# A change to a kernel

A Trainium2 kernel in raw Bass. Each change is traced through the code before it is run; then its result is given, and at the end why.

## The inputs

From the reference program:

~~~python
kernel_name = 'mk_prb_d1_jaxref_r8_866db7'
~~~

The reference program's inputs, by name, type and shape:

~~~text
L0_attn_x: float32 [8, 512, 128]
L0_attn_w_qkv: float32 [128, 3072]
L0_attn_w_out: float32 [1024, 128]
L0_attn_b_out: float32 [128]
L0_attn_logit_scale: float32 [16, 1, 1]
L0_ffn_Wqkv: float32 [6, 128, 3072]
L0_ffn_q_scale: float32 [6, 64]
L0_ffn_k_scale: float32 [6, 64]
L0_ffn_Wo: float32 [6, 1024, 128]
L0_ffn_ln_g: float32 [6, 128]
L0_ffn_ln_b: float32 [6, 128]
L0_ffn_W1: float32 [6, 128, 682]
L0_ffn_b1: float32 [6, 682]
L0_ffn_W2: float32 [6, 341, 128]
L0_ffn_b2: float32 [6, 128]
~~~

## The kernel

This version passes the check below. Parts that the changes do not touch are left out, as marked.

~~~python
from contextlib import ExitStack
import numpy as np
import concourse.bass as bass
from concourse import mybir
P = 128
ALU = mybir.AluOpType
ACT = mybir.ActivationFunctionType
F32 = mybir.dt.float32
I32 = mybir.dt.int32
BF16 = mybir.dt.bfloat16
X = mybir.AxisListType.X
DIM = 128
H, DH = 16, 64
PAIRS = H // 2
INNER = H * DH
WIN = 32
KEYS = 2 * WIN
SEQ = 512
NU = SEQ // P
NW = P // WIN
QK_SCALE = 8.0
MAX_LOG_SCALE = float(np.log(1.0 / 0.01))
NORM_FLOOR = 1e-24
EPS = 1e-5
FH = int(DIM * 4 * 2 / 3)
CH = [P, P, FH - 2 * P]
NC = len(CH)
ONES_ROW = 96
NEG = -1e30
RS = 11
RS_POOL = 12
TILES = H * NU
def build(nc, x_in, consts, a_logit, a_bout, a_wqk, a_wv, a_wo, l_wqk, l_wv, l_wo, l_scale, l_w1, l_w2, l_small, out):
    NB = x_in.shape[0]
    L = l_w1.shape[0]
    NBLK = NB * NU
    x_dram = x_in.rearrange("b (k p) d -> p (b k) d", p=P)
    out_dram = out.rearrange("b (k p) d -> b p k d", p=P)
    with ExitStack() as ctx:
        def sb(name, shape, dt=F32):
            return ctx.enter_context(nc.sbuf_tensor(name, shape, dt))
        credits = {}
        def sem(name, credit=0):
            s = ctx.enter_context(nc.semaphore(name))
            credits[name] = (s, credit)
            return s
        def at(name, n):
            return n + credits[name][1]
# ... lines 49 to 51 left out
        xsT = sb("xsT", [P, WIN + SEQ + 1])
        xdup = sb("xdup", [P, NW, 2, KEYS])
        xw = sb("xw", [P, NU, NW, DIM])
        qk = sb("qk", [P, 2 * INNER])
        sq = sb("sq", [P, 2 * INNER])
        t12 = sb("t12", [P, 4 * INNER])
# ... lines 58 to 74 left out
        onesd = sb("onesd", [P, P])
        ss = sb("ss", [P, 2 * H])
        c15 = sb("c15", [P, 2 * H])
        rn = sb("rn", [P, 2 * H])
        rt = sb("rt", [P, 2 * H])
# ... lines 80 to 84 left out
        st = sb("st", [P, NU, 6])
        agg = sb("agg", [P, NU, 2])
# ... lines 87 to 91 left out
        arn = sb("arn", [P, 2, 2 * H])
        art = sb("art", [P, 2, 2 * H])
        amx = sb("amx", [P, 4])
        anm = sb("anm", [P, 4])
        aden = sb("aden", [P, 4])
        ardn = sb("ardn", [P, 4])
        w1 = sb("w1", [P, 2 * FH])
        w1s = sb("w1s", [P, 2 * FH])
        w2 = sb("w2", [P, NC, DIM])
        sm = sb("sm", [P, 2 + 2 * NC])
        b1s = sb("b1s", [P, 2 * NC])
        fh = sb("fh", [P, 2, NC, SEQ])
        ident = cst[:, 0:P]
# ... lines 105 to 111 left out
        yA = y[:].rearrange("p h c -> p (h c)")
        xnb = pn[:, 0:SEQ]
        xnn = qT[:].rearrange("p h c -> p (h c)")[:, 0:SEQ]
        qkA, sqA = (qk[:], t1), (sq[:], t2)
        qnA = (qn[:], xw[:].rearrange("p u w d -> p (u w d)"))
        xnT = xsT[:, WIN:WIN + SEQ]
        fin = qk[:, 0:SEQ]
        fT = qk[:, SEQ:2 * SEQ]
        fdg = qk[:, 2 * SEQ:3 * SEQ]
        fd = sq[:, 0:SEQ]
        fsq = sq[:, SEQ:2 * SEQ]
        fxn = sq[:, 2 * SEQ:3 * SEQ]
        fg = t12[:, 0:2 * SEQ].rearrange("p (s c) -> p s c", s=2)
        ps = ctx.enter_context(nc.psum_tensor("ps", [P, 8 * 512], F32))
        def bank(n, w=1):
            return ps[:, 512 * n:512 * (n + w)]
        pool0, pool1, pool2, pool3 = bank(0, 2), bank(2, 2), bank(4, 2), bank(6, 2)
        ps_out, ps_x = bank(6), bank(7)
        ps_o = ps[:, 0:DIM]
# ... lines 131 to 210 left out
        l_y1sb = sem("l_y1sb", 2)
        l_o = sem("l_o", 1)
        l_x = sem("l_x", 1)
        f_w = sem("f_w")
        f_b = sem("f_b")
        f_bs = sem("f_bs")
        f_in = sem("f_in")
        f_xt = sem("f_xt", 1)
        f_T = sem("f_T")
        f_mu = sem("f_mu")
        f_d = sem("f_d")
        f_sq = sem("f_sq")
        f_var = sem("f_var")
        f_dg = sem("f_dg")
        f_bc = sem("f_bc")
        f_xn = sem("f_xn", 1)
        f_u = sem("f_u", 1)
        f_g = sem("f_g")
        f_h = sem("f_h", 2)
        f_o = sem("f_o", 2)
        f_x = sem("f_x", 2)
        s_fin = sem("s_fin")
        s_out = sem("s_out")
        def keys(odd, u):
            rows = slice(odd * DH, (odd + 1) * DH)
            return (kpad[rows].rearrange("p (a s) c -> p a s c", s=2)[:, :, odd, WIN + u * P:WIN + (u + 1) * P],
                    pool2[rows].rearrange("p (h c) -> p h c", h=PAIRS))
        DEPTH = 5
        def layer_blocks(eng, l, turn, after_first=None):
            g0 = l * NBLK
            for c in range(-DEPTH, 0):
                turn(g0, 0, c, NBLK)
                if c == -DEPTH and after_first:
                    after_first()
            whole = NB - 2
            with eng.Fori(0, whole) as b:
                for c in range(NU):
                    turn(g0 + b * NU, b * NU, c, NBLK)
            for b in range(whole, NB):
                for c in range(NU):
                    turn(g0 + b * NU, b * NU, c, (NB - b) * NU)
        def stages(c, left):
            return [0 <= c + k < left for k in range(DEPTH + 1)]
        def slot(h):
            return h % 2 * PAIRS + h // 2
        def heads(ap, n):
            return ap.rearrange("p (h d) -> p h d", h=n)
        def newton(pool, done, count, root, half, tmp):
            for step in range(RS_POOL):
                to, a, b, op = ((tmp, root, root, ALU.mult), (tmp, tmp, half, ALU.mult),
                                (tmp, c15[:], tmp, ALU.subtract), (root, root, tmp, ALU.mult))[step % 4]
                if step:
                    pool.wait_ge(done, count * RS_POOL + step)
                nc.gpsimd.tensor_tensor(to, a, b, op).then_inc(done, 1)
        def rsqrt(src, dst, tmp, calls, pre, const):
            steps = [0]
            def link(ins):
                steps[0] += 1
                ins.then_inc(s_rs, 1)
                if steps[0] < RS:
                    nc.vector.wait_ge(s_rs, calls * RS + steps[0])
            link(nc.vector.tensor_scalar(src[1], src[0], const, None, pre))
            v = src[1]
            link(nc.vector.tensor_scalar(dst.bitcast(I32), v.bitcast(I32), -0.5, float(0x5F3759DF), ALU.mult, ALU.add))
            for _ in range(3):
                link(nc.vector.scalar_tensor_tensor(out=tmp, in0=dst, scalar=-0.5, in1=dst, op0=ALU.mult, op1=ALU.mult))
                link(nc.vector.tensor_tensor(tmp, tmp, v, ALU.mult))
                link(nc.vector.scalar_tensor_tensor(out=dst, in0=tmp, scalar=1.5, in1=dst, op0=ALU.add, op1=ALU.mult))
        block = ctx.enter_context(nc.Block())
        @block.sync
        def _(sp):
            for s, credit in credits.values():
                if credit:
                    sp.sem_inc(s, credit)
            sp.dma_start(cst[:], consts[:, 0:P + 2 * KEYS]).then_inc(s_ld, 16)
            sp.dma_start(sc[:], a_logit.partition_broadcast(P)).then_inc(s_ld, 16)
            sp.dma_start(boutb[:], a_bout.partition_broadcast(P)).then_inc(s_ld, 16)
            sp.dma_start(tab[:].rearrange("p a b c d -> p (a b c d)"), consts[:, P + 2 * KEYS:]).then_inc(s_ld, 16)
            for b in range(NB):
                sp.dma_start(acc[:, b * SEQ:(b + 1) * SEQ].rearrange("p (k d) -> p k d", k=NU),
                             x_dram[:, b * NU:(b + 1) * NU, :]).then_inc(s_ld, 16)
            def attention_weights(wqk_dram, wv_dram, wo_dram):
                sp.dma_start(wqk[:], wqk_dram).then_inc(s_wa, 16)
                sp.dma_start(wv[:].rearrange("p h d -> p (h d)"), wv_dram).then_inc(s_wa, 16)
                sp.dma_start(wo[:].rearrange("p h d -> p (h d)"), wo_dram).then_inc(s_wa, 16)
            def layer_row(ap, l):
                return ap[bass.ds(l, 1)].rearrange("a p n -> (a p) n")
            def layer_attention_weights(l):
                attention_weights(layer_row(l_wqk, l), layer_row(l_wv, l), layer_row(l_wo, l))
            def ffn_weights(l):
                sp.dma_start(w1[:], layer_row(l_w1, l)).then_inc(s_wf, 16)
                sp.dma_start(w2[:].rearrange("p c d -> p (c d)"), layer_row(l_w2, l)).then_inc(s_wf, 16)
                sp.dma_start(sm[:], layer_row(l_small, l)).then_inc(s_wf, 16)
                sp.dma_start(qks[:].rearrange("p a d -> p (a d)"),
                             l_scale[bass.ds(l, 1)].rearrange("a n -> (a n)").partition_broadcast(P)).then_inc(s_wqs, 16)
            attention_weights(a_wqk, a_wv, a_wo)
            ffn_weights(0)
            sp.wait_ge(a_pj, 2 * NBLK)
            sp.wait_ge(s_m, 1)
            layer_attention_weights(0)
            if L > 1:
                with sp.Fori(1, L) as l:
                    sp.wait_ge(l_pk, at("l_pk", l * NBLK))
                    layer_attention_weights(l)
                    sp.wait_ge(f_x, at("f_x", l * NB))
                    ffn_weights(l)
            with sp.Fori(0, NB) as b:
                sp.wait_ge(s_fin, b + 1)
                sp.dma_start(out_dram[bass.ds(b, 1)].rearrange("b p k d -> p (b k) d"),
                             x[:, bass.ds(b * SEQ, SEQ)].rearrange("p (k d) -> p k d", k=NU)).then_inc(s_out, 16)
            sp.wait_ge(s_out, 16 * NB)
        @block.gpsimd
        def _(pool):
            nc.gpsimd.memset(onesd[:], 1.0 / DIM).then_inc(s_avg, 1)
            nc.gpsimd.memset(c15[:], 1.5).then_inc(s_avg, 1)
            pool.wait_ge(s_avg, 2)
            with pool.Fori(0, NB) as b:
                pool.wait_ge(a_xn, b + 1)
                nc.gpsimd.tensor_copy(x[:, bass.ds(b * SEQ, SEQ)], xnn).then_inc(a_xcp, 1)
                for u in range(NU):
                    g = b * NU + u
                    pool.wait_ge(a_gs, g + 1)
                    newton(pool, a_rs, g, arn[:, u % 2], ass[:, u % 2], art[:, u % 2])
            pool.wait_ge(a_acc, at("a_acc", NB))
            nc.gpsimd.memset(xsT[:], 0.0).then_inc(s_zero, 1)
            nc.gpsimd.memset(kpad[:], 0.0).then_inc(s_zero, 1)
            def turn(g, lb, c, left):
                has = stages(c, left)
                if has[3]:
                    n = c + 3
                    pool.wait_ge(l_rq, at("l_rq", g + (n + 1)))
                    nc.gpsimd.tensor_tensor(t1[:, 0:INNER], t1[:, 0:INNER], t2[:, 0:INNER], ALU.add).then_inc(l_rotq, 1)
                if has[1]:
                    n = c + 1
                    pool.wait_ge(l_rd, g + (n + 1))
                    pool.wait_ge(l_pt, at("l_pt", g + n))
                    nc.gpsimd.tensor_tensor(heads(pn[:], H), heads(es[:], H),
                                            rden[:].unsqueeze(2).to_broadcast([P, H, KEYS]), ALU.mult).then_inc(l_p, 1)
                if has[3]:
                    n = c + 3
                    pool.wait_ge(l_rk, at("l_rk", g + (n + 1)))
                    nc.gpsimd.tensor_tensor(t1[:, INNER:2 * INNER], t1[:, INNER:2 * INNER], t2[:, INNER:2 * INNER],
                                            ALU.add).then_inc(l_rotk, 1)
                    pool.wait_ge(l_gs, g + (n + 1))
                    newton(pool, l_rs, g + n, rn[:], ss[:], rt[:])
            with pool.Fori(0, L) as l:
                layer_blocks(pool, l, turn)
        @block.scalar
        def _(act):
            act.wait_ge(s_ld, 16 * (4 + NB))
            act.activation(identb[:], ident, ACT.Copy).then_inc(s_mask, 1)
            for m in range(2):
                act.activation(mask[:, m], cst[:, P + m * KEYS:P + (m + 1) * KEYS].unsqueeze(1)
                               .to_broadcast([P, H // 2, KEYS]), ACT.Copy).then_inc(s_mask, 1)
            act.wait_ge(s_sc, 1)
            act.activation(sc[:], sc[:], ACT.Exp).then_inc(s_sc, 1)
            act.wait_ge(s_sc, 2)
            def copy_tokens(b):
                act.wait_ge(a_xt, b + 1)
                act.activation(xnT, ps_x, ACT.Copy).then_inc(a_xtsb, 1)
# ... lines 371 to 415 left out
            def windows(u):
                a = xsT[:, u * P:u * P + KEYS]
                return bass.AP(a.tensor, a.offset, [list(a.ap[0]), [WIN, NW], [1, KEYS]])
            def copy_y(odd, src):
                return act.activation(y[:].rearrange("p (a s) (w q) -> p s w a q", s=2, w=NW)[:, odd],
                                      src.rearrange("p (w a q) -> p w a q", w=NW, a=PAIRS), ACT.Copy)
            def turn(g, lb, c, left):
# ... lines 423 to 428 left out
                if has[2]:
                    n = c + 2
                    act.wait_ge(l_tq, g + (n + 1))
                    act.wait_ge(l_s, at("l_s", g + n))
                    act.activation(qT[:].rearrange("p h c -> p (h c)"), pool0, ACT.Copy).then_inc(l_qT, 1)
                    act.wait_ge(l_tk, at("l_tk", g + (n + 1)))
                    act.activation(*keys(0, n % NU), ACT.Copy)
                    act.activation(*keys(1, n % NU), ACT.Copy).then_inc(l_kT, 1)
                if has[5]:
                    n = c + 5
                    act.wait_ge(l_xt, at("l_xt", g + (n - 1)))
                    act.activation(xin[:, n % 2], x[:, bass.ds((lb + n) * DIM, DIM)], ACT.Copy).then_inc(l_xin, 1)
                if has[1]:
                    n = c + 1
                    act.wait_ge(l_pt, at("l_pt", g + (n + 1)))
                    act.wait_ge(l_y, at("l_y", g + n))
                    act.activation(pT[:].rearrange("p h c -> p (h c)"), pool2, ACT.Copy).then_inc(l_pT, 1)
                if has[4]:
                    n = c + 4
                    act.wait_ge(l_xw, at("l_xw", g + (n + 1)))
                    act.wait_ge(l_y, at("l_y", g + (n - 3)))
                    act.activation(xw[:, n % NU].rearrange("p w d -> p (w d)"), ps_x, ACT.Copy).then_inc(l_xwsb, 1)
                if has[5]:
                    n = c + 5
# ... lines 453 to 456 left out
                    act.activation(xsT[DH:P, WIN + 1 + u * P:WIN + 1 + (u + 1) * P], ps_x[DH:P, 0:P],
                                   ACT.Copy).then_inc(l_xsT, 1)
                    act.wait_ge(l_xsT, g + (n + 1))
                    act.wait_ge(l_xw, at("l_xw", g + n))
# ... lines 461 to 469 left out
                if has[4]:
                    n = c + 4
                    act.wait_ge(l_pq, g + (n + 1))
                    act.wait_ge(l_ss, at("l_ss", g + n))
                    act.activation(sq[:, 0:INNER], pool3, ACT.Square).then_inc(l_sqq, 1)
                if has[2]:
                    n = c + 2
                    act.wait_ge(l_sub, at("l_sub", g + (n + 1)))
                    act.activation(es[:], es[:], ACT.Exp, scale=QK_SCALE).then_inc(l_e, 1)
            def ffn_in(n, b):
                act.wait_ge(f_xt, at("f_xt", n))
                act.activation(fin, x[:, bass.ds(b * SEQ, SEQ)], ACT.Copy).then_inc(f_in, 1)
            def ffn_copy(n):
                act.wait_ge(f_xt, at("f_xt", n + 1))
                act.activation(fT[0:DH, :], bank(0)[0:DH, :], ACT.Copy)
                act.activation(fT[DH:P, 1:SEQ], bank(0)[DH:P, 0:SEQ - 1], ACT.Copy).then_inc(f_T, 1)
            def ffn_square(n):
                act.wait_ge(f_d, n + 1)
                act.activation(fsq, fd, ACT.Square).then_inc(f_sq, 1)
            def ffn_gelu(n, c):
                act.wait_ge(f_u, at("f_u", n * NC + (c + 1)))
                act.wait_ge(f_h, at("f_h", n * NC + (c - 1)))
                act.activation(fg[0:CH[c], c % 2], bank((5, 7, 5)[c])[0:CH[c], :], ACT.Gelu,
                               bias=b1s[0:CH[c], NC + c:NC + c + 1]).then_inc(f_g, 1)
            act.wait_ge(s_zero, 2)
            act.wait_ge(a_xcp, at("a_xcp", NB))
            with act.Fori(0, L) as l:
                act.wait_ge(f_x, at("f_x", l * NB))
                layer_blocks(act, l, turn)
                act.wait_ge(l_x, at("l_x", l * NBLK + NU))
                ffn_in(l * NB, 0)
                act.wait_ge(f_xt, at("f_xt", l * NB + 1))
                act.activation(fT[DH:P, 0:1], xsT[DH:P, 0:1], ACT.Copy)
                ffn_copy(l * NB)
                act.wait_ge(l_x, at("l_x", (l + 1) * NBLK))
                ffn_in(l * NB + 1, 1)
                ffn_square(l * NB)
                ffn_copy(l * NB + 1)
                ffn_in(l * NB + 2, 2)
                act.wait_ge(f_bs, l + 1)
                def ffn_turn(n, b, ahead):
                    ffn_gelu(n, 0)
                    if ahead >= 1:
                        ffn_square(n + 1)
                    ffn_gelu(n, 1)
                    ffn_gelu(n, 2)
                    if ahead >= 2:
                        ffn_copy(n + 2)
                    if ahead >= 3:
                        ffn_in(n + 3, b + 3)
                with act.Fori(0, NB - 3) as b:
                    ffn_turn(l * NB + b, b, 3)
                for ahead in (2, 1, 0):
                    ffn_turn(l * NB + (NB - 1 - ahead), NB - 1 - ahead, ahead)
        @block.vector
        def _(dve):
            def fold(n):
                dve.wait_ge(s_m, n + 1)
                nc.vector.tensor_copy(mh[:].rearrange("p h d -> p (h d)"), bank(2, 4)).then_inc(s_msb, 1)
            dve.wait_ge(s_ld, 16 * (4 + NB))
            nc.vector.tensor_scalar(sc[:], sc[:], MAX_LOG_SCALE, None, ALU.min).then_inc(s_sc, 1)
            nc.vector.memset(fh[DH:P, :, NC - 1], 0.0).then_inc(s_row, 1)
            dve.wait_ge(s_row, 1)
            nc.vector.memset(fh[ONES_ROW:ONES_ROW + 1, :, NC - 1], 1.0).then_inc(s_row, 1)
            fold(0)
            dve.wait_ge(s_sc, 2)
            with dve.Fori(0, NB) as b:
                for u in range(NU):
                    if u == 0:
                        dve.wait_ge(a_mvc, at("a_mvc", b))
                    stat = nc.vector.bn_stats(st[:, u], acc[:, bass.ds(b * SEQ + u * P, P)])
                stat.then_inc(a_st, 1)
                dve.wait_ge(a_st, b + 1)
                nc.vector.memset(rt[:, 0:NU], 0.0)
                for u in range(NU):
                    stat = nc.vector.bn_aggr(agg[:, u], st[:, u])
                stat.then_inc(a_mv, 1)
                dve.wait_ge(a_mv, at("a_mv", b + 1))
                nc.vector.tensor_copy(mv[:, bass.ds(b * NU, NU)], agg[:]).then_inc(a_mvc, 1)
            dve.wait_ge(a_mvc, at("a_mvc", NB))
            rsqrt((mv[:, :, 1], av[:]), rstd[:], artmp[:], 0, ALU.add, EPS)
            dve.wait_ge(s_rs, RS)
            def normalize_tokens(b):
                tokens = acc[:, bass.ds(b * SEQ, SEQ)]
                dve.wait_ge(a_xcp, at("a_xcp", b))
                nc.vector.tensor_tensor(heads(xnn, NU), heads(tokens, NU),
                                        mv[:, bass.ds(b * NU, NU), 0:1].to_broadcast([P, NU, DIM]), ALU.subtract).then_inc(a_dev, 1)
                dve.wait_ge(a_dev, b + 1)
                nc.vector.tensor_tensor(heads(xnn, NU), heads(xnn, NU),
                                        rstd[:, bass.ds(b * NU, NU)].unsqueeze(2).to_broadcast([P, NU, DIM]),
                                        ALU.mult).then_inc(a_xn, 1)
            def attend(b, more):
                tokens = acc[:, bass.ds(b * SEQ, SEQ)]
                def norms(u):
                    g = b * NU + u
                    half = ass[:, u % 2]
                    dve.wait_ge(a_sq, g + 1)
                    nc.vector.tensor_reduce(half, heads(sqA[u % 2], 2 * H), X, ALU.add).then_inc(a_ss, 1)
                    dve.wait_ge(a_ss, g + 1)
                    nc.vector.tensor_scalar(half, half, NORM_FLOOR, 0.5, ALU.max, ALU.mult).then_inc(a_fl, 1)
                    dve.wait_ge(a_fl, g + 1)
                    nc.vector.tensor_scalar(arn[:, u % 2].bitcast(I32), half.bitcast(I32), -0.5,
                                            float(0x5F3759DF - (1 << 22)), ALU.mult, ALU.add).then_inc(a_gs, 1)
                def normalize(u):
                    g, v = b * NU + u, u % 2
                    dve.wait_ge(a_rs, (g + 1) * RS_POOL)
                    dve.wait_ge(a_t, at("a_t", (g - 1) * 2))
                    nc.vector.tensor_tensor(heads(qnA[v], 2 * H), heads(qkA[v], 2 * H),
                                            arn[:, v].unsqueeze(2).to_broadcast([P, 2 * H, DH]), ALU.mult).then_inc(a_qn, 1)
# ... lines 579 to 609 left out
            FIRST = 1
            def scale_tables(l):
                dve.wait_ge(s_wqs, (l + 1) * 16)
                nc.vector.tensor_tensor(tabl[:, 0].rearrange("p b c d -> p b (c d)"), tab[:, 0].rearrange("p b c d -> p b (c d)"),
                                        qks[:].rearrange("p c d -> p (c d)").unsqueeze(1).to_broadcast([P, NU, 2 * DH]),
                                        ALU.mult)
                for lo, hi in ((0, DH // 2), (DH // 2, 0)):
                    t = nc.vector.tensor_tensor(tabl[:, 1, :, :, lo:lo + DH // 2], tab[:, 1, :, :, lo:lo + DH // 2],
                                                qks[:, :, hi:hi + DH // 2].unsqueeze(1).to_broadcast([P, NU, 2, DH // 2]),
                                                ALU.mult)
                t.then_inc(s_tab, 1)
                dve.wait_ge(s_tab, l + 1)
# ... lines 622 to 631 left out
            def turn(g, lb, c, left):
# ... lines 633 to 639 left out
                if has[3]:
# ... lines 641 to 644 left out
                    rotate(1, n, pool1, l_rk)
                    nc.vector.tensor_reduce(ss[:], heads(sq[:], 2 * H), X, ALU.add).then_inc(l_ss, 1)
                    dve.wait_ge(l_ss, at("l_ss", g + (n + 1)))
                    nc.vector.tensor_scalar(ss[:], ss[:], NORM_FLOOR, 0.5, ALU.max, ALU.mult).then_inc(l_fl, 1)
                    dve.wait_ge(l_fl, g + (n + 1))
                    nc.vector.tensor_scalar(rn[:].bitcast(I32), ss[:].bitcast(I32), -0.5, float(0x5F3759DF - (1 << 22)),
                                            ALU.mult, ALU.add).then_inc(l_gs, 1)
                if has[0]:
                    n = c
                    dve.wait_ge(l_o, at("l_o", g + (n + 1)))
                    xb = x[:, bass.ds((lb + n) * DIM, DIM)]
                    nc.vector.tensor_tensor(xb, xb, ps_o, ALU.add).then_inc(l_x, 1)
                if has[2]:
                    n = c + 2
# ... lines 659 to 662 left out
                    nc.vector.tensor_tensor(heads(es[:], H), heads(pool1, H),
                                            mx[:].unsqueeze(2).to_broadcast([P, H, KEYS]), ALU.subtract).then_inc(l_sub, 1)
                if has[3]:
                    n = c + 3
# ... lines 667 to 670 left out
                    nc.vector.tensor_tensor(heads(qn[:], 2 * H), heads(t1, 2 * H),
                                            rn[:].unsqueeze(2).to_broadcast([P, 2 * H, DH]), ALU.mult).then_inc(l_qn, 1)
                if has[4]:
                    n = c + 4
# ... lines 675 to 678 left out
            def ffn_bias(l):
                dve.wait_ge(s_wf, (l + 1) * 48)
                nc.vector.tensor_scalar(w1s[:], w1[:], sm[:, 0:1], None, ALU.mult).then_inc(f_w, 1)
                dve.wait_ge(f_b, l + 1)
                for half in range(2):
                    c0 = half * NC
                    nc.vector.tensor_tensor(b1s[:, c0:c0 + NC - 1], sm[:, 2 + c0:1 + c0 + NC], bank(1)[:, c0:c0 + NC - 1], ALU.add)
                    last = nc.vector.tensor_tensor(b1s[0:CH[-1], c0 + NC - 1:c0 + NC], sm[0:CH[-1], 1 + c0 + NC:2 + c0 + NC],
                                                   bank(1)[0:CH[-1], c0 + NC - 1:c0 + NC], ALU.add)
                last.then_inc(f_bs, 1)
                dve.wait_ge(f_bs, l + 1)
            def ffn_deviation(n):
                dve.wait_ge(f_mu, n + 1)
                dve.wait_ge(f_xn, at("f_xn", n))
                nc.vector.tensor_tensor(fd, fT, bank(1), ALU.subtract).then_inc(f_d, 1)
            def ffn_rstd(n):
                dve.wait_ge(f_var, n + 1)
                rsqrt((bank(2)[:, 0:NU], ss[:, 0:NU]), rn[:, 0:NU], rt[:, 0:NU], n + FIRST, ALU.add, EPS)
                dve.wait_ge(s_rs, (n + (FIRST + 1)) * RS)
                for k in range(NU):
                    dg = nc.vector.tensor_scalar(fdg[:, k * P:(k + 1) * P], ident, rn[:, k:k + 1], float(DIM),
                                                 ALU.mult, ALU.mult)
                dg.then_inc(f_dg, 1)
            def ffn_norm(n):
                dve.wait_ge(f_bc, n + 1)
                dve.wait_ge(f_u, at("f_u", n * NC))
                nc.vector.tensor_tensor(fxn, fd, bank(3), ALU.mult).then_inc(f_xn, 1)
            def ffn_gate(n, parity, c):
                dve.wait_ge(f_g, n * NC + (c + 1))
                if c == 0:
                    dve.wait_ge(f_o, at("f_o", n - 1))
                nc.vector.scalar_tensor_tensor(out=fh[0:CH[c], parity, c], in0=bank((4, 6, 4)[c])[0:CH[c], :],
                                               scalar=b1s[0:CH[c], c:c + 1], in1=fg[0:CH[c], c % 2],
                                               op0=ALU.add, op1=ALU.mult).then_inc(f_h, 1)
            def ffn_add(n, b):
                dve.wait_ge(f_o, at("f_o", n + 1))
                xb = x[:, bass.ds(b * SEQ, SEQ)]
                nc.vector.tensor_tensor(xb, xb, bank(6), ALU.add).then_inc(f_x, 1)
            with dve.Fori(0, L) as l:
                fold(l + 1)
                scale_tables(l)
                layer_blocks(dve, l, turn)
                n0 = l * NB
                ffn_bias(l)
                ffn_deviation(n0)
                ffn_rstd(n0)
                ffn_norm(n0)
                def ffn_turn(b, parity, first=False, last=False):
                    n = l * NB + b
                    if not last:
                        ffn_deviation(n + 1)
                    ffn_gate(n, parity, 0)
                    ffn_gate(n, parity, 1)
                    if not last:
                        ffn_rstd(n + 1)
                    ffn_gate(n, parity, 2)
                    if not last:
                        ffn_norm(n + 1)
                    if not first:
                        ffn_add(n - 1, b - 1)
                ffn_turn(0, 0, first=True)
                with dve.Fori(0, NB // 2 - 1) as pair:
                    ffn_turn(pair * 2 + 1, 1)
                    ffn_turn(pair * 2 + 2, 0)
                ffn_turn(NB - 1, 1, last=True)
                ffn_add(l * NB + (NB - 1), NB - 1)
            dve.wait_ge(f_x, at("f_x", L * NB))
            with dve.Fori(0, NB) as b:
                xb = x[:, bass.ds(b * SEQ, SEQ)]
                nc.vector.tensor_tensor(xb, xb, acc[:, bass.ds(b * SEQ, SEQ)], ALU.add).then_inc(s_fin, 1)
        @block.tensor
        def _(pe):
            def fold(n):
                pe.wait_ge(s_wa, (n + 1) * 48)
                for h in range(H):
                    rows = slice(h % 2 * DH, (h % 2 + 1) * DH)
                    to = slot(h)
                    m = nc.tensor.matmul(bank(2 + to // 4)[:, to % 4 * DIM:(to % 4 + 1) * DIM], wv[rows, h // 2], wo[rows, h // 2],
                                         start=True, stop=True)
                m.then_inc(s_m, 1)
            def project(src, i, pool):
                for s in range(2):
                    m = nc.tensor.matmul(pool[:, s * 512:(s + 1) * 512], src,
                                         wqk[:, i * INNER + s * 512:i * INNER + (s + 1) * 512], start=True, stop=True)
                return m
            def transposes(i, pool, src):
                for a in range(PAIRS):
                    t = nc.tensor.transpose(pool[:, a * P:(a + 1) * P], src[:, i * INNER + a * P:i * INNER + (a + 1) * P], ident)
                return t
# ... lines 768 to 773 left out
            def transpose_tokens(b):
                pe.wait_ge(a_xn, b + 1)
                for u in range(NU):
                    t = nc.tensor.transpose(ps_x[:, u * P:(u + 1) * P], xnn[:, u * P:(u + 1) * P], ident)
                t.then_inc(a_xt, 1)
            def attend(b, more):
                pe.wait_ge(a_xtsb, b + 1)
                for u in range(NU + 2):
# ... lines 782 to 793 left out
                def scores(n):
                    h, qb = n // NU, n % NU
                    rows = slice(h % 2 * DH, (h % 2 + 1) * DH)
                    if n >= 3:
                        pe.wait_ge(a_e, b * TILES + (n - 2))
                    nc.tensor.matmul(bank(sbank[n % 3]), qTA[rows, h // 2, qb * P:(qb + 1) * P], kTA[rows, h // 2, :],
                                     start=True, stop=True).then_inc(a_s, 1)
# ... lines 801 to 836 left out
            def turn(g, lb, c, left):
# ... lines 838 to 894 left out
                if has[5]:
                    n = c + 5
                    pe.wait_ge(l_xin, g + (n + 1))
                    pe.wait_ge(l_xwsb, at("l_xwsb", g + n))
                    nc.tensor.transpose(ps_x[:, 0:P], xin[:, n % 2], ident).then_inc(l_xt, 1)
                if has[1]:
                    n = c + 1
                    pe.wait_ge(l_pT, g + (n + 1))
                    pe.wait_ge(l_xwsb, at("l_xwsb", g + (n + 1)))
                    pe.wait_ge(l_x, at("l_x", g + n))
                    windows_times(n, (pool2, pool0)).then_inc(l_y, 1)
                if has[4]:
# ... lines 907 to 920 left out
            def windows_times(n, pools):
                for w in range(NW):
                    for odd in range(2):
                        rows = slice(odd * KEYS, (odd + 1) * KEYS)
                        m = nc.tensor.matmul(pools[odd][:, w * PAIRS * WIN:(w + 1) * PAIRS * WIN], xw[rows, n % NU, w],
                                             pT[rows, :, w * WIN:(w + 1) * WIN], start=True, stop=True)
                return m
            def ffn_transpose(n):
                pe.wait_ge(f_in, n + 1)
                for k in range(NU):
                    t = nc.tensor.transpose(bank(0)[:, k * P:(k + 1) * P], fin[:, k * P:(k + 1) * P], ident)
                t.then_inc(f_xt, 1)
            def ffn_mean(n):
                pe.wait_ge(f_T, n + 1)
                nc.tensor.matmul(bank(1), onesd[:], fT, start=True, stop=True).then_inc(f_mu, 1)
            def ffn_variance(n):
                pe.wait_ge(f_sq, n + 1)
                for k in range(NU):
                    m = nc.tensor.matmul(bank(2)[:, k:k + 1], fsq[:, k * P:(k + 1) * P], onesd[:, 0:1], start=True, stop=True)
                m.then_inc(f_var, 1)
            def ffn_spread(n):
                pe.wait_ge(f_dg, n + 1)
                nc.tensor.matmul(bank(3), onesd[:], fdg, start=True, stop=True).then_inc(f_bc, 1)
            def ffn_up(n, c):
                if c == 0:
                    pe.wait_ge(f_xn, at("f_xn", n + 1))
                elif c == 1:
                    pe.wait_ge(f_x, at("f_x", n - 1))
                else:
                    pe.wait_ge(f_h, at("f_h", n * NC + 1))
                for half in range(2):
                    m = nc.tensor.matmul(bank((4, 6, 4)[c] + half)[0:CH[c], :],
                                         w1s[:, half * FH + c * P:half * FH + c * P + CH[c]], fxn, start=True, stop=True)
                m.then_inc(f_u, 1)
            def ffn_down(n, parity, done):
                pe.wait_ge(f_h, at("f_h", done))
                for k in range(NU):
                    for c in range(NC):
                        rows = P if c < NC - 1 else ONES_ROW + 1
                        m = nc.tensor.matmul(bank(6)[:, k * DIM:(k + 1) * DIM], fh[0:rows, parity, c, k * P:(k + 1) * P],
                                             w2[0:rows, c], start=(c == 0), stop=(c == NC - 1))
                m.then_inc(f_o, 1)
            with pe.Fori(0, L) as l:
                fold(l + 1)
                layer_blocks(pe, l, turn, after_first=lambda: pe.wait_ge(s_msb, l + 2))
                pe.wait_ge(l_x, at("l_x", (l + 1) * NBLK))
                ffn_transpose(l * NB)
                pe.wait_ge(s_wf, (l + 1) * 48)
                pe.wait_ge(f_w, l + 1)
                for half in range(2):
                    for c in range(NC):
                        col = half * NC + c
                        m = nc.tensor.matmul(bank(1)[0:CH[c], col:col + 1],
                                             w1[:, half * FH + c * P:half * FH + c * P + CH[c]], sm[:, 1:2], start=True, stop=True)
                m.then_inc(f_b, 1)
                pe.wait_ge(f_bs, l + 1)
                ffn_mean(l * NB)
                ffn_transpose(l * NB + 1)
                ffn_variance(l * NB)
                ffn_spread(l * NB)
                def ffn_turn(b, parity, ahead, first=False):
                    n = l * NB + b
                    ffn_up(n, 0)
                    if ahead >= 1:
                        ffn_mean(n + 1)
                    ffn_up(n, 1)
                    if ahead >= 1:
                        ffn_variance(n + 1)
                    ffn_up(n, 2)
                    if ahead >= 2:
                        ffn_transpose(n + 2)
                    if not first:
                        ffn_down(n - 1, 1 - parity, n * NC + 2)
                    if ahead >= 1:
                        ffn_spread(n + 1)
                ffn_turn(0, 0, 2, first=True)
                with pe.Fori(0, NB // 2 - 2) as pair:
                    ffn_turn(pair * 2 + 1, 1, 2)
                    ffn_turn(pair * 2 + 2, 0, 2)
                ffn_turn(NB - 3, 1, 2)
                ffn_turn(NB - 2, 0, 1)
                ffn_turn(NB - 1, 1, 0)
                pe.wait_ge(f_x, at("f_x", l * NB + (NB - 1)))
                ffn_down(l * NB + (NB - 1), 1, (l + 1) * NB * NC)
def constants():
    q = np.arange(P)[:, None]
    key = np.arange(KEYS)[None, :]
    inside = (q % WIN <= key) & (key <= q % WIN + WIN)
    first = inside & ((q >= WIN) | (key >= WIN))
    masks = [np.where(m, 0.0, NEG) for m in (first, inside)]
    half = np.arange(0, DH, 2, dtype=np.float32)
    inv_freq = (np.float32(1.0) / np.float32(10000.0) ** (half / np.float32(DH))).astype(np.float32)
    t = np.arange(SEQ, dtype=np.float32)
    freqs = t[:, None] * inv_freq[None, :]
    freqs = np.concatenate([freqs, freqs], -1)
    base = (half + np.float32(0.4 * DH)) / np.float32(1.4 * DH)
    scale = base[None, :] ** ((t - SEQ // 2) / np.float32(WIN // 2))[:, None]
    scale = np.concatenate([scale, scale], -1)
    sign = np.where(np.arange(DH) < DH // 2, -1.0, 1.0)
    cos, sin = np.cos(freqs), np.sin(freqs) * sign
    tables = np.stack([np.stack([cos * scale, cos / scale], 1), np.stack([sin * scale, sin / scale], 1)])
    tables = tables.reshape(2, NU, P, 2, DH).transpose(2, 0, 1, 3, 4).reshape(P, -1)
    return np.ascontiguousarray(np.concatenate([np.eye(P)] + masks + [tables], 1).astype(np.float32))
def pairs_of_heads(w):
    lead = w.shape[:-2]
    n = w.shape[-1]
    w = w.reshape(*lead, PAIRS, P, n)
    return np.ascontiguousarray(np.moveaxis(w, -3, -2)).reshape(*lead, P, PAIRS * n)
def kernel(**inputs):
# ... lines 1030 to 1034 left out
    L = wqkv.shape[0]
# ... lines 1036 to 1042 left out
    for half in range(2):
# ... lines 1044 to 1064 left out
    aps = {k: nc.dram_tensor(f"in_{k}", v.shape, F32, kind="ExternalInput").ap() for k, v in arrays.items()}
    out = nc.dram_tensor("out_0_dram", x_in.shape, F32, kind="ExternalOutput").ap()
# ... lines 1067 to 1070 left out
~~~

## The check

Each version is built for the chip and then run in the instruction-level simulator with its race detector on. The run must end, and the outputs must be finite and agree with the reference within bounds. A version can fail by a data race, a semaphore race, a deadlock, NaN or inf, wrong values, a read of memory that it has not written, or a refusal by the build. The simulator fills memory that was never written with NaN and refuses most reads of bytes that still belong to an earlier tile.

## Change 1, to the kernel above

~~~diff
--- before.py
+++ after.py
@@ -95,6 +95,7 @@
         anm = sb("anm", [P, 4])
         aden = sb("aden", [P, 4])
         ardn = sb("ardn", [P, 4])
+        xsh = sb("xsh", [P, 2, NU, DIM])
         w1 = sb("w1", [P, 2 * FH])
         w1s = sb("w1s", [P, 2 * FH])
         w2 = sb("w2", [P, NC, DIM])
@@ -115,13 +116,9 @@
         qkA, sqA = (qk[:], t1), (sq[:], t2)
         qnA = (qn[:], xw[:].rearrange("p u w d -> p (u w d)"))
         xnT = xsT[:, WIN:WIN + SEQ]
-        fin = qk[:, 0:SEQ]
-        fT = qk[:, SEQ:2 * SEQ]
-        fdg = qk[:, 2 * SEQ:3 * SEQ]
-        fd = sq[:, 0:SEQ]
-        fsq = sq[:, SEQ:2 * SEQ]
+        fnt = sq[:, 0:SEQ]
         fxn = sq[:, 2 * SEQ:3 * SEQ]
-        fg = t12[:, 0:2 * SEQ].rearrange("p (s c) -> p s c", s=2)
+        fg = t12[:, 0:NC * SEQ].rearrange("p (s c) -> p s c", s=NC)
         ps = ctx.enter_context(nc.psum_tensor("ps", [P, 8 * 512], F32))
         def bank(n, w=1):
             return ps[:, 512 * n:512 * (n + w)]
@@ -214,19 +211,16 @@
         f_w = sem("f_w")
         f_b = sem("f_b")
         f_bs = sem("f_bs")
-        f_in = sem("f_in")
-        f_xt = sem("f_xt", 1)
-        f_T = sem("f_T")
-        f_mu = sem("f_mu")
-        f_d = sem("f_d")
-        f_sq = sem("f_sq")
-        f_var = sem("f_var")
-        f_dg = sem("f_dg")
-        f_bc = sem("f_bc")
+        f_zero = sem("f_zero")
+        f_ld = sem("f_ld")
+        f_st = sem("f_st")
+        f_mv = sem("f_mv")
         f_xn = sem("f_xn", 1)
+        f_xt = sem("f_xt")
+        f_T = sem("f_T", 1)
         f_u = sem("f_u", 1)
         f_g = sem("f_g")
-        f_h = sem("f_h", 2)
+        f_h = sem("f_h", 3)
         f_o = sem("f_o", 2)
         f_x = sem("f_x", 2)
         s_fin = sem("s_fin")
@@ -308,12 +302,28 @@
             sp.wait_ge(a_pj, 2 * NBLK)
             sp.wait_ge(s_m, 1)
             layer_attention_weights(0)
+            def shifted_tokens(l):
+                def load(b, slot):
+                    rows = x[:, bass.ds(b * SEQ, SEQ)].rearrange("p (k d) -> p k d", k=NU)
+                    sp.dma_start(xsh[:, slot, :, 0:DH], rows[:, :, 0:DH]).then_inc(f_ld, 16)
+                    sp.dma_start(xsh[1:P, slot, :, DH:DIM], rows[0:P - 1, :, DH:DIM]).then_inc(f_ld, 16)
+                    sp.dma_start(xsh[0:1, slot, 1:NU, DH:DIM], rows[P - 1:P, 0:NU - 1, DH:DIM]).then_inc(f_ld, 16)
+                for b in range(2):
+                    sp.wait_ge(l_x, at("l_x", l * NBLK + (b + 1) * NU))
+                    load(b, b)
+                with sp.Fori(1, NB // 2) as pair:
+                    for slot in range(2):
+                        sp.wait_ge(f_xn, at("f_xn", l * NB + pair * 2 + (slot - 1)))
+                        load(pair * 2 + slot, slot)
+            sp.wait_ge(f_zero, 1)
             if L > 1:
                 with sp.Fori(1, L) as l:
                     sp.wait_ge(l_pk, at("l_pk", l * NBLK))
                     layer_attention_weights(l)
+                    shifted_tokens(l - 1)
                     sp.wait_ge(f_x, at("f_x", l * NB))
                     ffn_weights(l)
+            shifted_tokens(L - 1)
             with sp.Fori(0, NB) as b:
                 sp.wait_ge(s_fin, b + 1)
                 sp.dma_start(out_dram[bass.ds(b, 1)].rearrange("b p k d -> p (b k) d"),
@@ -476,51 +486,30 @@
                     n = c + 2
                     act.wait_ge(l_sub, at("l_sub", g + (n + 1)))
                     act.activation(es[:], es[:], ACT.Exp, scale=QK_SCALE).then_inc(l_e, 1)
-            def ffn_in(n, b):
-                act.wait_ge(f_xt, at("f_xt", n))
-                act.activation(fin, x[:, bass.ds(b * SEQ, SEQ)], ACT.Copy).then_inc(f_in, 1)
             def ffn_copy(n):
-                act.wait_ge(f_xt, at("f_xt", n + 1))
-                act.activation(fT[0:DH, :], bank(0)[0:DH, :], ACT.Copy)
-                act.activation(fT[DH:P, 1:SEQ], bank(0)[DH:P, 0:SEQ - 1], ACT.Copy).then_inc(f_T, 1)
-            def ffn_square(n):
-                act.wait_ge(f_d, n + 1)
-                act.activation(fsq, fd, ACT.Square).then_inc(f_sq, 1)
+                act.wait_ge(f_xt, n + 1)
+                act.activation(fxn, bank(0), ACT.Copy).then_inc(f_T, 1)
             def ffn_gelu(n, c):
                 act.wait_ge(f_u, at("f_u", n * NC + (c + 1)))
-                act.wait_ge(f_h, at("f_h", n * NC + (c - 1)))
-                act.activation(fg[0:CH[c], c % 2], bank((5, 7, 5)[c])[0:CH[c], :], ACT.Gelu,
+                act.wait_ge(f_h, at("f_h", (n - 1) * NC + (c + 1)))
+                act.activation(fg[0:CH[c], c], bank((5, 7, 3)[c])[0:CH[c], :], ACT.Gelu,
                                bias=b1s[0:CH[c], NC + c:NC + c + 1]).then_inc(f_g, 1)
             act.wait_ge(s_zero, 2)
             act.wait_ge(a_xcp, at("a_xcp", NB))
             with act.Fori(0, L) as l:
                 act.wait_ge(f_x, at("f_x", l * NB))
                 layer_blocks(act, l, turn)
-                act.wait_ge(l_x, at("l_x", l * NBLK + NU))
-                ffn_in(l * NB, 0)
-                act.wait_ge(f_xt, at("f_xt", l * NB + 1))
-                act.activation(fT[DH:P, 0:1], xsT[DH:P, 0:1], ACT.Copy)
                 ffn_copy(l * NB)
-                act.wait_ge(l_x, at("l_x", (l + 1) * NBLK))
-                ffn_in(l * NB + 1, 1)
-                ffn_square(l * NB)
-                ffn_copy(l * NB + 1)
-                ffn_in(l * NB + 2, 2)
                 act.wait_ge(f_bs, l + 1)
-                def ffn_turn(n, b, ahead):
+                def ffn_turn(n, more):
                     ffn_gelu(n, 0)
-                    if ahead >= 1:
-                        ffn_square(n + 1)
                     ffn_gelu(n, 1)
                     ffn_gelu(n, 2)
-                    if ahead >= 2:
-                        ffn_copy(n + 2)
-                    if ahead >= 3:
-                        ffn_in(n + 3, b + 3)
-                with act.Fori(0, NB - 3) as b:
-                    ffn_turn(l * NB + b, b, 3)
-                for ahead in (2, 1, 0):
-                    ffn_turn(l * NB + (NB - 1 - ahead), NB - 1 - ahead, ahead)
+                    if more:
+                        ffn_copy(n + 1)
+                with act.Fori(0, NB - 1) as b:
+                    ffn_turn(l * NB + b, True)
+                ffn_turn(l * NB + (NB - 1), False)
         @block.vector
         def _(dve):
             def fold(n):
@@ -528,6 +517,7 @@
                 nc.vector.tensor_copy(mh[:].rearrange("p h d -> p (h d)"), bank(2, 4)).then_inc(s_msb, 1)
             dve.wait_ge(s_ld, 16 * (4 + NB))
             nc.vector.tensor_scalar(sc[:], sc[:], MAX_LOG_SCALE, None, ALU.min).then_inc(s_sc, 1)
+            nc.vector.memset(xsh[0:1, :, 0, DH:DIM], 0.0).then_inc(f_zero, 1)
             nc.vector.memset(fh[DH:P, :, NC - 1], 0.0).then_inc(s_row, 1)
             dve.wait_ge(s_row, 1)
             nc.vector.memset(fh[ONES_ROW:ONES_ROW + 1, :, NC - 1], 1.0).then_inc(s_row, 1)
@@ -687,53 +677,47 @@
                                                    bank(1)[0:CH[-1], c0 + NC - 1:c0 + NC], ALU.add)
                 last.then_inc(f_bs, 1)
                 dve.wait_ge(f_bs, l + 1)
-            def ffn_deviation(n):
-                dve.wait_ge(f_mu, n + 1)
-                dve.wait_ge(f_xn, at("f_xn", n))
-                nc.vector.tensor_tensor(fd, fT, bank(1), ALU.subtract).then_inc(f_d, 1)
-            def ffn_rstd(n):
-                dve.wait_ge(f_var, n + 1)
-                rsqrt((bank(2)[:, 0:NU], ss[:, 0:NU]), rn[:, 0:NU], rt[:, 0:NU], n + FIRST, ALU.add, EPS)
+            def ffn_norm(n, slot):
+                dve.wait_ge(f_ld, (n + 1) * 48)
+                for k in range(NU):
+                    stat = nc.vector.bn_stats(st[:, k], xsh[:, slot, k])
+                stat.then_inc(f_st, 1)
+                dve.wait_ge(f_st, n + 1)
+                nc.vector.memset(rt[:, 0:NU], 0.0)
+                for k in range(NU):
+                    stat = nc.vector.bn_aggr(agg[:, k], st[:, k])
+                stat.then_inc(f_mv, 1)
+                dve.wait_ge(f_mv, n + 1)
+                rsqrt((agg[:, :, 1], ss[:, 0:NU]), rn[:, 0:NU], rt[:, 0:NU], n + FIRST, ALU.add, EPS)
                 dve.wait_ge(s_rs, (n + (FIRST + 1)) * RS)
+                dve.wait_ge(f_T, at("f_T", n))
                 for k in range(NU):
-                    dg = nc.vector.tensor_scalar(fdg[:, k * P:(k + 1) * P], ident, rn[:, k:k + 1], float(DIM),
-                                                 ALU.mult, ALU.mult)
-                dg.then_inc(f_dg, 1)
-            def ffn_norm(n):
-                dve.wait_ge(f_bc, n + 1)
-                dve.wait_ge(f_u, at("f_u", n * NC))
-                nc.vector.tensor_tensor(fxn, fd, bank(3), ALU.mult).then_inc(f_xn, 1)
+                    norm = nc.vector.tensor_scalar(fnt[:, k * P:(k + 1) * P], xsh[:, slot, k], agg[:, k, 0:1], rn[:, k:k + 1],
+                                                   ALU.subtract, ALU.mult)
+                norm.then_inc(f_xn, 1)
             def ffn_gate(n, parity, c):
                 dve.wait_ge(f_g, n * NC + (c + 1))
                 if c == 0:
                     dve.wait_ge(f_o, at("f_o", n - 1))
-                nc.vector.scalar_tensor_tensor(out=fh[0:CH[c], parity, c], in0=bank((4, 6, 4)[c])[0:CH[c], :],
-                                               scalar=b1s[0:CH[c], c:c + 1], in1=fg[0:CH[c], c % 2],
+                nc.vector.scalar_tensor_tensor(out=fh[0:CH[c], parity, c], in0=bank((4, 6, 2)[c])[0:CH[c], :],
+                                               scalar=b1s[0:CH[c], c:c + 1], in1=fg[0:CH[c], c],
                                                op0=ALU.add, op1=ALU.mult).then_inc(f_h, 1)
             def ffn_add(n, b):
                 dve.wait_ge(f_o, at("f_o", n + 1))
                 xb = x[:, bass.ds(b * SEQ, SEQ)]
-                nc.vector.tensor_tensor(xb, xb, bank(6), ALU.add).then_inc(f_x, 1)
+                nc.vector.tensor_tensor(xb, xb, bank(1), ALU.add).then_inc(f_x, 1)
             with dve.Fori(0, L) as l:
                 fold(l + 1)
                 scale_tables(l)
                 layer_blocks(dve, l, turn)
-                n0 = l * NB
+                ffn_norm(l * NB, 0)
                 ffn_bias(l)
-                ffn_deviation(n0)
-                ffn_rstd(n0)
-                ffn_norm(n0)
                 def ffn_turn(b, parity, first=False, last=False):
                     n = l * NB + b
                     if not last:
-                        ffn_deviation(n + 1)
-                    ffn_gate(n, parity, 0)
-                    ffn_gate(n, parity, 1)
-                    if not last:
-                        ffn_rstd(n + 1)
-                    ffn_gate(n, parity, 2)
-                    if not last:
-                        ffn_norm(n + 1)
+                        ffn_norm(n + 1, 1 - parity)
+                    for c in range(NC):
+                        ffn_gate(n, parity, c)
                     if not first:
                         ffn_add(n - 1, b - 1)
                 ffn_turn(0, 0, first=True)
@@ -926,45 +910,31 @@
                                              pT[rows, :, w * WIN:(w + 1) * WIN], start=True, stop=True)
                 return m
             def ffn_transpose(n):
-                pe.wait_ge(f_in, n + 1)
+                pe.wait_ge(f_xn, at("f_xn", n + 1))
                 for k in range(NU):
-                    t = nc.tensor.transpose(bank(0)[:, k * P:(k + 1) * P], fin[:, k * P:(k + 1) * P], ident)
+                    t = nc.tensor.transpose(bank(0)[:, k * P:(k + 1) * P], fnt[:, k * P:(k + 1) * P], ident)
                 t.then_inc(f_xt, 1)
-            def ffn_mean(n):
-                pe.wait_ge(f_T, n + 1)
-                nc.tensor.matmul(bank(1), onesd[:], fT, start=True, stop=True).then_inc(f_mu, 1)
-            def ffn_variance(n):
-                pe.wait_ge(f_sq, n + 1)
-                for k in range(NU):
-                    m = nc.tensor.matmul(bank(2)[:, k:k + 1], fsq[:, k * P:(k + 1) * P], onesd[:, 0:1], start=True, stop=True)
-                m.then_inc(f_var, 1)
-            def ffn_spread(n):
-                pe.wait_ge(f_dg, n + 1)
-                nc.tensor.matmul(bank(3), onesd[:], fdg, start=True, stop=True).then_inc(f_bc, 1)
             def ffn_up(n, c):
                 if c == 0:
-                    pe.wait_ge(f_xn, at("f_xn", n + 1))
-                elif c == 1:
-                    pe.wait_ge(f_x, at("f_x", n - 1))
-                else:
-                    pe.wait_ge(f_h, at("f_h", n * NC + 1))
+                    pe.wait_ge(f_T, at("f_T", n + 1))
+                pe.wait_ge(f_h, at("f_h", (n - 1) * NC + (c + 1)))
                 for half in range(2):
-                    m = nc.tensor.matmul(bank((4, 6, 4)[c] + half)[0:CH[c], :],
+                    m = nc.tensor.matmul(bank((4, 6, 2)[c] + half)[0:CH[c], :],
                                          w1s[:, half * FH + c * P:half * FH + c * P + CH[c]], fxn, start=True, stop=True)
                 m.then_inc(f_u, 1)
             def ffn_down(n, parity, done):
                 pe.wait_ge(f_h, at("f_h", done))
+                pe.wait_ge(f_x, at("f_x", n))
                 for k in range(NU):
                     for c in range(NC):
                         rows = P if c < NC - 1 else ONES_ROW + 1
-                        m = nc.tensor.matmul(bank(6)[:, k * DIM:(k + 1) * DIM], fh[0:rows, parity, c, k * P:(k + 1) * P],
+                        m = nc.tensor.matmul(bank(1)[:, k * DIM:(k + 1) * DIM], fh[0:rows, parity, c, k * P:(k + 1) * P],
                                              w2[0:rows, c], start=(c == 0), stop=(c == NC - 1))
                 m.then_inc(f_o, 1)
             with pe.Fori(0, L) as l:
                 fold(l + 1)
                 layer_blocks(pe, l, turn, after_first=lambda: pe.wait_ge(s_msb, l + 2))
                 pe.wait_ge(l_x, at("l_x", (l + 1) * NBLK))
-                ffn_transpose(l * NB)
                 pe.wait_ge(s_wf, (l + 1) * 48)
                 pe.wait_ge(f_w, l + 1)
                 for half in range(2):
@@ -973,34 +943,21 @@
                         m = nc.tensor.matmul(bank(1)[0:CH[c], col:col + 1],
                                              w1[:, half * FH + c * P:half * FH + c * P + CH[c]], sm[:, 1:2], start=True, stop=True)
                 m.then_inc(f_b, 1)
+                ffn_transpose(l * NB)
                 pe.wait_ge(f_bs, l + 1)
-                ffn_mean(l * NB)
-                ffn_transpose(l * NB + 1)
-                ffn_variance(l * NB)
-                ffn_spread(l * NB)
-                def ffn_turn(b, parity, ahead, first=False):
+                def ffn_turn(b, parity, first=False, last=False):
                     n = l * NB + b
-                    ffn_up(n, 0)
-                    if ahead >= 1:
-                        ffn_mean(n + 1)
-                    ffn_up(n, 1)
-                    if ahead >= 1:
-                        ffn_variance(n + 1)
-                    ffn_up(n, 2)
-                    if ahead >= 2:
-                        ffn_transpose(n + 2)
+                    for c in range(NC):
+                        ffn_up(n, c)
+                    if not last:
+                        ffn_transpose(n + 1)
                     if not first:
-                        ffn_down(n - 1, 1 - parity, n * NC + 2)
-                    if ahead >= 1:
-                        ffn_spread(n + 1)
-                ffn_turn(0, 0, 2, first=True)
-                with pe.Fori(0, NB // 2 - 2) as pair:
-                    ffn_turn(pair * 2 + 1, 1, 2)
-                    ffn_turn(pair * 2 + 2, 0, 2)
-                ffn_turn(NB - 3, 1, 2)
-                ffn_turn(NB - 2, 0, 1)
-                ffn_turn(NB - 1, 1, 0)
-                pe.wait_ge(f_x, at("f_x", l * NB + (NB - 1)))
+                        ffn_down(n - 1, 1 - parity, n * NC)
+                ffn_turn(0, 0, first=True)
+                with pe.Fori(0, NB // 2 - 1) as pair:
+                    ffn_turn(pair * 2 + 1, 1)
+                    ffn_turn(pair * 2 + 2, 0)
+                ffn_turn(NB - 1, 1, last=True)
                 ffn_down(l * NB + (NB - 1), 1, (l + 1) * NB * NC)
 def constants():
     q = np.arange(P)[:, None]
~~~

### Trace

1. Diff, in order.
 - New SBUF `xsh` [128, 2, 4, 128] fp32, 4096 bytes per partition. Growth is small and the declarations are partly left out, so no sum is formed.
 - `fin, fT, fdg, fd, fsq` go. `fnt = sq[:,0:512]` arrives, `fxn` stays at `sq[:,1024:1536]`, and `fg` becomes three slots of `t12`.
 - Nine FFN semaphores go. `f_zero, f_ld, f_st, f_mv` arrive, the credit of `f_xt` goes, `f_T` gets credit 1, `f_h` credit 3.
 - SP: `shifted_tokens` issues three DMAs per batch, x to `xsh`, all on `f_ld`.
 - ACT: one copy, bank 0 to `fxn`; gelu from banks 5, 7, 3.
 - DVE: memset of `xsh` row 0; `ffn_norm` with bn_stats and rsqrt; gates from banks 4, 6, 2; add from bank 1.
 - PE: transpose of `fnt` into bank 0; ups into (4,5), (6,7), (2,3); down into bank 1.

2. Does `xsh` hold the shifted tokens? Channels 0..63 copy straight. Channels 64..127 of partition p take partition p-1 of the same k. Partition 0 takes partition 127 of k-1 for k=1..3, and k=0 is the memset zero, whose bytes no DMA writes. That matches the old `fT` with column 0 taken from `xsT`. The memset is ordered by `sp.wait_ge(f_zero, 1)`. Every byte is defined.

3. Slot reuse of `xsh`. For batch m≥2, SP waits `at("f_xn", l*NB+m-1)` = l*NB+m, with credit 1, so norms 0..m-2 of this layer are done. Slot m%2 was last read by norm m-2. For m=2 that is norm 0. For m=NB-1 it is norm NB-3. The overwrite is safe. In the next layer batch 0 waits on `l_x`, which DVE raises after all old norms. x is changed by `ffn_add(m)` only after norm m waited for its load.

4. Does `dve.wait_ge(f_ld, (n + 1) * 48)` name one set of increments? In `shifted_tokens(0)`, SP waits `l_x` ≥ 1+4, issues A0, B0, C0 (16 each), then waits `l_x` ≥ 1+8 and issues A1, B1, C1. Nothing between these groups waits on `f_ld` or on any consumer of batch 0. With L>1, SP also first waits `l_pk` for the whole layer, so the blocks of batches 0 and 1 are probably long done and six DMAs go out back to back. DVE reaches its wait for 48 only after `layer_blocks`, when up to 96 increments are on their way.

5. Does the issuing queue order them? The Trainium skill's DMA page says that completion is not FIFO per issuing engine, and that a shared semaphore can be filled by the early engine completions of a later DMA. It observed stale partitions and asks for one semaphore per in-flight slot. B0 covers 127 partitions and falls on one engine under that page's rule for k, while A1 spreads over 16. HWDGE posts the remaining 16-k immediately: B0 gives 15 at once, and C0, with slowest non-unit dimension 3, gives 13 at once. A0's 16 plus 15 plus 13 is 44. Four further increments from A1 make 48 while B0's single data engine is still writing. Then `bn_stats(st[:, 0], xsh[:, 0, 0])` reads `xsh[1:128,0,:,64:128]` unfinished. This is not closed by any line.

6. A middle trip: load m=4 needs norm 2 only, while norm 3 waits for 4*48=192 within the layer. Load 3 was issued after norm 1 and may still be in flight, so increments of load 4 can meet 192. The last pair behaves the same. Compare the old multi-DMA waits: `s_ld` is awaited at its full total; `s_wa` at 48 is followed by new loads only after `s_m` ≥ 1; `s_wf` reloads after `f_x`. Each printed count there leaves no later group outstanding. `f_ld` differs.

7. DVE hazards in `ffn_norm`. bn_aggr(n+1) overwrites `agg`, which norm n's tensor_scalars read as pointers. Between them stands `wait_ge(f_st, ...)`, raised by a later DVE instruction in the strict FIFO queue, so the reads are past. The `rt` memset is followed by bn_aggr and the `f_mv` wait before rsqrt writes `rt`. `rn` is read after `s_rs` reaches (n+2)*11. These close.

8. `fnt` and bank 0. Norm n waits `at("f_T", n)` = n+1: copies through n-1 are done, so transpose n-1 is done. Transpose n+1 writes bank 0 after up(n,0) waited for copy n. `fxn` is rewritten by copy n+1 after `f_xt`, which follows ups(n) on PE, and matmuls complete in program order. Good.

9. Banks of the ups. up(n,c) waits f_h ≥ (n-1)*3+c+4, meaning gate(n-1,c) is done. First trip: n=0, c=0 asks for 1, credit 3 covers it. Gelu slots use the same count. Gate (n-1,c) implies its gelu, so banks 5, 7, 3 are free too. Each gate reads one PSUM tensor plus SBUF scalar and input, which is legal.

10. Bank 1. Bias columns are read before `f_bs`, which PE awaits. down(n) waits `f_x` ≥ n+2, n adds done, and all gates of n. `fh` parity reuse waits on `f_o` ≥ n+1, downs through n-2. Fine.

11. Deadlock? DVE norm(0) needs the loads only, then the bias meets PE; PE transposes 0, ACT copies 0. DVE norm(1) needs copy 0. PE ups(0), transpose 1 on norm 1. Turn n: norm(n+1) needs copy n, which needs gelus n-1 but not gates n. Last turn: no norm, gates, add(NB-2), then add(NB-1) after the last down. It runs through. SP's next weights wait `f_x` after its loads; no cycle. Parts of `turn` are left out, and this rests on printed lines.

12. Weighing: arithmetic, banks and buffer reuse hold. The fault is `f_ld`: a threshold of 48 with two load groups unordered, present from the first FFN norm on any schedule where both are issued. It shows as a semaphore race, a wait that different increments can meet; the data race on `xsh` is its consequence and the alternative naming. The values might even come out right in a simulator that finishes DMAs in order, so a pass remains possible if the detector orders one queue.

Verdict before the run: it fails with a semaphore race (chance of passing: 21 in 100).

### Result

The version failed with a semaphore race.

~~~text
SemaphoreRace: DVE (I-4867) waits for semaphore $186 f_ld >= 48, which can be met by SP (I-140) (incremented it to 16), SP (I-141) (incremented it to 32), SP (I-142) (incremented it to 48) and also by SP (I-146) (incremented it to 64), SP (I-147) (incremented it to 80), SP (I-148) (incremented it to 96): on hardware the wait may pass after either.
~~~

## Trying a fix

Steps 4 and 5 found it: the DVE wait for `f_ld` at 48 can be met by I-140 to I-142, batch 0, or by I-146 to I-148, batch 1. Each `xsh` slot needs its own semaphore, reloaded only behind `f_xn` or `l_x`; step 6's later trips too.

~~~diff
--- before.py
+++ after.py
@@ -213,5 +213,5 @@
         f_bs = sem("f_bs")
         f_zero = sem("f_zero")
-        f_ld = sem("f_ld")
+        f_ld = (sem("f_ld0"), sem("f_ld1"))
         f_st = sem("f_st")
         f_mv = sem("f_mv")
@@ -306,7 +306,7 @@
                 def load(b, slot):
                     rows = x[:, bass.ds(b * SEQ, SEQ)].rearrange("p (k d) -> p k d", k=NU)
-                    sp.dma_start(xsh[:, slot, :, 0:DH], rows[:, :, 0:DH]).then_inc(f_ld, 16)
-                    sp.dma_start(xsh[1:P, slot, :, DH:DIM], rows[0:P - 1, :, DH:DIM]).then_inc(f_ld, 16)
-                    sp.dma_start(xsh[0:1, slot, 1:NU, DH:DIM], rows[P - 1:P, 0:NU - 1, DH:DIM]).then_inc(f_ld, 16)
+                    sp.dma_start(xsh[:, slot, :, 0:DH], rows[:, :, 0:DH]).then_inc(f_ld[slot], 16)
+                    sp.dma_start(xsh[1:P, slot, :, DH:DIM], rows[0:P - 1, :, DH:DIM]).then_inc(f_ld[slot], 16)
+                    sp.dma_start(xsh[0:1, slot, 1:NU, DH:DIM], rows[P - 1:P, 0:NU - 1, DH:DIM]).then_inc(f_ld[slot], 16)
                 for b in range(2):
                     sp.wait_ge(l_x, at("l_x", l * NBLK + (b + 1) * NU))
@@ -679,5 +679,5 @@
                 dve.wait_ge(f_bs, l + 1)
             def ffn_norm(n, slot):
-                dve.wait_ge(f_ld, (n + 1) * 48)
+                dve.wait_ge(f_ld[slot], (n + (2 - slot)) * 24)
                 for k in range(NU):
                     stat = nc.vector.bn_stats(st[:, k], xsh[:, slot, k])
~~~

Each slot takes 48 per load, so batch n of slot s asks for (n + 2 - s) * 24: 48 for n = 0 and 1, 96 for n = 2 and 3. The next load of a slot follows `f_xn` or `l_x`, which DVE raises after that slot's wait. The count rests on an even NB, which the paired loops already need. One more semaphore is small; the main risk is a second fault that the stop at the first wait hid. Chance of passing: 85 in 100.

The patched version passed the check.

The run confirms that one semaphore per `xsh` slot passes the check; the patched version was not run on a chip. The patch cures the fault: loads of both slots may still be in flight together, and nothing of the change is given up; the cost is one more semaphore. The two hunks of the wait and the increments belong together. No other printed wait needs the same mending.

## Why change 1 failed

The Trainium skill's DMA page gives the hardware rule: completion is not FIFO per issuing engine, and DMAs in flight on one semaphore can fill each other's count. Where only DMAs raise the semaphore, an increment that a wait did not count is safe only if it is ordered after the wait or after the increments that the wait counted.

Before the change the FFN input was copied by ACT under `f_in`, raised by that engine alone, so no DMA count was shared there.

The result could be wrong on a chip: `bn_stats` could read `xsh` before its rows land.

The trace in hindsight. The verdict before the run was right. Step 5 decided it, on the `f_ld` groups set out in step 4. Its 16 + 15 + 13 = 44, plus four from the next load, recounts to 48 under the skill page's engine rule; that interleaving is not run. Step 6's middle trip also holds.

Step 1 is false in "Nine FFN semaphores go": nine declarations are removed, but `f_xt` and `f_T` are declared again, so seven names go. Step 5 is too wide where it lets `bn_stats(st[:, 0], xsh[:, 0, 0])` read `xsh[1:128,0,:,64:128]`: that call reads only k=0 of it, and the loop's four calls together read the whole.

The result settles step 12's doubt whether the detector orders one queue: it does not order these DMAs' increments. Step 11 rests partly on left-out lines of `turn`. The patched version has the same banks and buffer reuse, and it passed.

To carry over. When a change feeds double-buffered slots by DMA and all slots count on one semaphore, check whether a later slot's load can be issued both before the wait for the earlier one has passed and before the increments that this wait counts have arrived. If it can, the count does not identify the landed slot, even from one issuing queue; one semaphore per in-flight slot does, provided that the slot's next load is ordered after its wait or after the increments that the wait counts.
